# A change to a kernel

A Trainium2 kernel in Tile. Each change is traced through the code before it is run; then its result is given, and at the end why.

## The inputs

From the reference program:

~~~python
kernel_name = 'mk_adj_resnorm_d2_adj_128_ddecc1'
def setup_inputs(seed: int = 0):
    np.random.seed(seed)
    _w = jnp.asarray
    def _rec_inputs():
        import jax
        import jax.numpy as jnp
        _gk = jax.random.key(seed)
        x = -0.0005207 + 1.001 * jax.random.normal(jax.random.fold_in(_gk, 1), (3327, 128), jnp.float32)
        _a = jax.random.bernoulli(jax.random.fold_in(_gk, 2), 0.00120228, (3327, 3327))
        _a = jnp.logical_or(_a, jnp.eye(3327, dtype=bool))
        _af = _a.astype(jnp.float32)
        _af = _af * jax.random.uniform(jax.random.fold_in(_gk, 3), (3327, 3327), jnp.float32, 0.05, 1)
        adj = _af
        return x, adj
    x, adj = _rec_inputs()
    def _L0_gnn_setup():
        import jax, jax.numpy as jnp
        import numpy as np
        N = 16384
        IN_DIM = 128
        OUT_DIM = 128
        def _message(X, A, W):
            deg = jnp.sum(A, axis=1, keepdims=True)
            A_norm = A / jnp.where(deg > 0, deg, 1.0)
            return A_norm @ X @ W
        key = jax.random.key(seed)
        k1, k2, k3, k4 = jax.random.split(key, 4)
        X = jax.random.normal(k1, (N, IN_DIM), dtype=jnp.float32)
        A = jax.random.uniform(k2, (N, N), dtype=jnp.float32)
        W_in = jax.random.normal(k3, (IN_DIM, OUT_DIM), dtype=jnp.float32) / np.sqrt(IN_DIM)
        W_out = jax.random.normal(k4, (IN_DIM, OUT_DIM), dtype=jnp.float32) / np.sqrt(IN_DIM)
        return {'X': X, 'A': A, 'W_in': W_in, 'W_out': W_out}
    _L0_gnn_all = _L0_gnn_setup()
    _L0_gnn_in = {k: v for k, v in _L0_gnn_all.items() if k in ('W_in', 'W_out', )}
    del _L0_gnn_all
    def _L1_gnn_setup():
        import jax, jax.numpy as jnp
        import numpy as np
        N = 1024
        D = 128
        H = 8
        key = jax.random.key(seed)
        ks = jax.random.split(key, 7)
        s = (D * H) ** (-0.5)
        return {'x': jax.random.normal(ks[0], (N, D), dtype=jnp.float32), 'spatial_encoding': jax.random.normal(ks[1], (N, N), dtype=jnp.float32), 'edge_encoding': jax.random.normal(ks[2], (N, N), dtype=jnp.float32), 'Wq': jax.random.normal(ks[3], (D * H, D), dtype=jnp.float32) * s, 'Wk': jax.random.normal(ks[4], (D * H, D), dtype=jnp.float32) * s, 'Wv': jax.random.normal(ks[5], (D * H, D), dtype=jnp.float32) * s, 'Wo': jax.random.normal(ks[6], (D, D * H), dtype=jnp.float32) * s}
    _L1_gnn_all = _L1_gnn_setup()
    _L1_gnn_in = {k: v for k, v in _L1_gnn_all.items() if k in ('Wq', 'Wk', 'Wv', 'Wo', )}
    del _L1_gnn_all
    return {
        "x": x,
        "adj": adj,
        "L0_gnn_W_in": _L0_gnn_in["W_in"],
        "L0_gnn_W_out": _L0_gnn_in["W_out"],
        "L1_gnn_Wq": _L1_gnn_in["Wq"],
        "L1_gnn_Wk": _L1_gnn_in["Wk"],
        "L1_gnn_Wv": _L1_gnn_in["Wv"],
        "L1_gnn_Wo": _L1_gnn_in["Wo"],
    }
~~~

## The kernel

This version passes the check below. Parts that the changes do not touch are left out, as marked.

~~~python
from contextlib import ExitStack
import concourse.bass as bass
import concourse.tile as tile
from concourse import mybir
from concourse._compat import with_exitstack
from concourse.bass import ds
from concourse.masks import make_identity
F32 = mybir.dt.float32
BF16 = mybir.dt.bfloat16
U32 = mybir.dt.uint32
I32 = mybir.dt.int32
AF = mybir.ActivationFunctionType
ALU = mybir.AluOpType
AX = mybir.AxisListType
ENG = mybir.EngineType
PSUM = bass.MemoryType.PSUM
DRAM = bass.MemoryType.DRAM
P = 128
N = 3327
NT = 26
NP = NT * P
D = 128
H = 8
HEADS = D
G = NP * D
NB = 512
BLOCKS = [(n0, min(NB, N - n0)) for n0 in range(0, N, NB)]
GH = 4
NG = HEADS // GH
PARTS = 3
QROWS = [0, 0, 0, 1, 1, 2]
KROWS = [(0, 3), (3, 2), (5, 1)]
KR = 8 * len(QROWS)
VW = H + 1
CW = 10
SLOTS = 16
EPS = 1e-5
LOWEST = -3.0e38
MW = 1024
THIRD = N // 3
STRIPE = 26
PACE = 4
LEAD = 34
def bank_cuts(width):
    return [(c, min(NB, width - c)) for c in range(0, width, NB)]
@with_exitstack
def gnn_layers(ctx: ExitStack, tc: tile.TileContext, x, adj, adjt, w_in, w_out, wq, wk, wv, wo, out):
    nc = tc.nc
    const = ctx.enter_context(tc.tile_pool(name="const", bufs=1))
    dram = ctx.enter_context(tc.tile_pool(name="dram", bufs=1, space=DRAM))
    ident = const.tile([P, P], F32, name="ident")
    make_identity(nc, ident)
    eps = const.tile([P, 1], F32, name="eps")
    nc.vector.memset(eps, EPS)
    x1 = const.tile([P, NT, D], F32, name="x1")
    near = const.tile([P, NT, SLOTS], U32, name="near")
    weight = const.tile([P, NT, SLOTS], F32, name="weight")
    gain = const.tile([P, NT, SLOTS], F32, name="gain")
    bad = const.tile([1, 1], I32, name="bad")
    q_d = dram.tile([PARTS * H, G + N], BF16, name="q_d")
    k_d = dram.tile([PARTS * H, G], BF16, name="k_d")
    v_d = dram.tile([G, VW], F32, name="v_d")
    qf_d = dram.tile([G, H], F32, name="qf_d")
    kf_d = dram.tile([G, H], F32, name="kf_d")
    kn_d = dram.tile([N, HEADS * H], F32, name="kn_d")
    vn_d = dram.tile([N, HEADS * H], F32, name="vn_d")
    ones_d = dram.tile([2, NP], BF16, name="ones_d")
    negmax_d = dram.tile([NG * len(BLOCKS), 2, GH * NB], BF16, name="negmax_d")
    flatmax_d = dram.tile([2, G], BF16, name="flatmax_d")
    o_d = dram.tile([H + 1, G], F32, name="o_d")
    near_d = dram.tile([G, CW], F32, name="near_d")
    def layernorm(rows, stats, small, dst):
        nt = rows.shape[1]
        for t in range(nt):
            st = small.tile([P, nc.vector.BN_STATS_DIM], F32, name="st")
            nc.vector.bn_stats(st, rows[:, t, :])
            nc.vector.bn_aggr(stats[:, t, :], st)
        std = small.tile([P, nt], F32, name="std")
        nc.scalar.activation(std, stats[:, :, 1], AF.Sqrt, bias=eps)
        rstd = small.tile([P, nt], F32, name="rstd")
        nc.vector.reciprocal(rstd, std)
        for t in range(nt):
            nc.vector.tensor_scalar(
                dst(t), rows[:, t, :], stats[:, t, 0:1], rstd[:, t : t + 1], op0=ALU.subtract, op1=ALU.mult
            )
    with ExitStack() as c0:
        keep = c0.enter_context(tc.tile_pool(name="keep", bufs=1))
        x0 = keep.tile([P, NT, D], F32, name="x0")
        nc.sync.dma_start(x0, x.rearrange("(t p) d -> p t d", p=P))
        ws = {}
        for name, w, width in (("w_in", w_in, D), ("w_out", w_out, D), ("wq", wq, H * D), ("wk", wk, H * D), ("wv", wv, H * D)):
            ws[name] = keep.tile([P, width], F32, name=name)
            nc.gpsimd.dma_start(ws[name], w)
        x1t = keep.tile([P, NP], F32, name="x1t")
        with ExitStack() as c1:
            big = c1.enter_context(tc.tile_pool(name="big", bufs=1))
            rows = c1.enter_context(tc.tile_pool(name="rows", bufs=6))
            small = c1.enter_context(tc.tile_pool(name="small", bufs=2))
            unread = big.tile([P, N], BF16, name="unread")
            count = big.tile([P, NT], F32, name="count")
            below = big.tile([P, NT], F32, name="below")
            top_w = big.tile([P, NT, 3 * 8], F32, name="top_w")
            top_at = big.tile([P, NT, 3 * 8], U32, name="top_at")
            slot = big.tile([P, NT, SLOTS], U32, name="slot")
            recip, yt = {}, {}
            with tc.tile_pool(name="ps_acc", bufs=1, space=PSUM) as ps_acc:
                for name, a, other in (("out", adj, "in"), ("in", adjt, "out")):
                    acc = ps_acc.tile([P, len(BLOCKS), NB], F32, name="acc")
                    deg = big.tile([P, NT], F32, name=f"deg_{other}")
                    for t in range(NT):
                        a_t = rows.tile([P, N], F32, name="a_t")
                        (nc.sync, nc.scalar)[t % 2].dma_start(a_t, a[t * P : (t + 1) * P, :])
                        nc.scalar.activation(unread, a_t, AF.Copy, accum_out=deg[:, t : t + 1])
                        for b, (n0, w) in enumerate(BLOCKS):
                            nc.tensor.matmul(acc[:, b, :w], x0[:, t, :], a_t[:, n0 : n0 + w], start=t == 0, stop=t == NT - 1)
                        if name == "in":
                            nc.scalar.activation(unread, a_t, AF.Relu, scale=-1.0, accum_out=below[:, t : t + 1])
                            continue
                        nc.scalar.activation(unread, a_t, AF.Sign, accum_out=count[:, t : t + 1])
                        for c in range(3):
# ... lines 121 to 125 left out
                        rest = small.tile([P, 3 * 8], F32, name="rest")
# ... lines 127 to 129 left out
                    yt[name] = big.tile([P, NP], F32, name=f"yt_{name}")
# ... lines 131 to 133 left out
                    pos = big.tile([P, NT], F32, name=f"pos_{other}")
                    nc.vector.scalar_tensor_tensor(pos, deg, 0.0, deg, op0=ALU.is_gt, op1=ALU.mult)
                    recip[other] = big.tile([P, NT], F32, name=f"recip_{other}")
                    nc.vector.scalar_tensor_tensor(recip[other], deg, 0.0, pos, op0=ALU.is_le, op1=ALU.add)
                    nc.vector.reciprocal(recip[other], recip[other])
            where = big.tile([P, NT, SLOTS], F32, name="where")
            slot_f = big.tile([P, NT, SLOTS], F32, name="slot_f")
            nc.vector.tensor_copy(slot_f, slot)
            at_f = big.tile([P, NT, 3 * 8], F32, name="at_f")
# ... lines 143 to 145 left out
            place = big.tile([P, 3 * 8], F32, name="place")
            for c in range(3 * 8):
                nc.gpsimd.memset(place[:, c : c + 1], float(c))
            for t0 in range(0, NT, 2):
                these = slice(t0, t0 + 2)
                shape = [P, 2, SLOTS, 3 * 8]
                hit = small.tile(shape, F32, name="hit")
# ... lines 153 to 159 left out
                nc.vector.tensor_reduce(where[:, these, :], hit, axis=AX.X, op=ALU.add)
            nc.vector.tensor_scalar(where, where, float(N - 1), None, op0=ALU.min)
            nc.vector.tensor_copy(near, where)
            with tc.tile_pool(name="ps_mix", bufs=2, space=PSUM) as ps_mix:
                for t in range(NT):
                    for name in ("in", "out"):
                        mix = ps_mix.tile([P, D], F32, name=f"mix_{name}")
                        nc.tensor.matmul(mix, yt[name][:, t * P : (t + 1) * P], ws[f"w_{name}"], start=True, stop=True)
                        nc.vector.scalar_tensor_tensor(
                            x0[:, t, :], mix, recip[name][:, t : t + 1], x0[:, t, :], op0=ALU.mult, op1=ALU.add
                        )
                stats = big.tile([P, NT, 2], F32, name="stats")
                layernorm(x0, stats, small, lambda t: x1[:, t, :])
                for t0 in range(0, NT, 4):
                    tr = ps_mix.tile([P, 4, P], F32, name="tr")
                    n = min(4, NT - t0)
                    for t in range(n):
                        nc.tensor.transpose(tr[:, t, :], x1[:, t0 + t, :], ident)
                    nc.scalar.copy(x1t[:, t0 * P : (t0 + n) * P], tr[:, :n, :])
                over = small.tile([P, NT], F32, name="over")
                used = small.tile([P, NT, SLOTS], F32, name="used")
                nc.vector.tensor_scalar(used, weight, 0.0, None, op0=ALU.is_gt)
                nc.vector.tensor_reduce(over, used, axis=AX.X, op=ALU.add)
                nc.vector.tensor_tensor(over, over, count, op=ALU.not_equal)
                nc.vector.tensor_add(over, over, below)
                nc.vector.tensor_tensor(used[:, :, 1:], where[:, :, 1:], where[:, :, : SLOTS - 1], op=ALU.is_equal)
                nc.vector.tensor_mul(used[:, :, 1:], used[:, :, 1:], weight[:, :, 1:])
                twice = small.tile([P, NT], F32, name="twice")
                nc.vector.tensor_reduce(twice, used[:, :, 1:], axis=AX.X, op=ALU.max)
                nc.vector.tensor_add(over, over, twice)
                most = small.tile([P, 1], F32, name="most")
                nc.vector.reduce_max(most, over, axis=AX.X)
                mark = small.tile([P, 1], F32, name="mark")
                nc.vector.tensor_scalar(mark, most, 0.0, None, op0=ALU.is_gt)
                ones = small.tile([P, 1], F32, name="ones")
                nc.vector.memset(ones, 1.0)
                marks = ps_mix.tile([1, 1], F32, name="marks", bufs=1)
                nc.tensor.matmul(marks, mark, ones, start=True, stop=True)
                nc.vector.tensor_copy(bad, marks)
        with ExitStack() as c1:
            stage = c1.enter_context(tc.tile_pool(name="stage", bufs=2))
            vbuf = c1.enter_context(tc.tile_pool(name="vbuf", bufs=1))
            ps_pr = c1.enter_context(tc.tile_pool(name="ps_pr", bufs=4, space=PSUM))
            ones = vbuf.tile([2, NP], BF16, name="ones")
            nc.gpsimd.memset(ones, 1.0)
            nc.gpsimd.dma_start(ones_d, ones)
            nc.gpsimd.dma_start(flatmax_d[:, HEADS * N :], ones[:, : G - HEADS * N])
            zeros = vbuf.tile([1, G - HEADS * N, CW], F32, name="zeros")
            nc.gpsimd.memset(zeros, 0.0)
            nc.gpsimd.dma_start(near_d[HEADS * N :, :].rearrange("(o g) w -> o g w", o=1), zeros)
            nc.gpsimd.dma_start(
                o_d[:, HEADS * N :].rearrange("(o h) g -> o h g", o=1),
                zeros.rearrange("p g w -> p (g w)")[:, : (H + 1) * (G - HEADS * N)].rearrange("p (h g) -> p h g", h=H + 1),
            )
            v_sb = [vbuf.tile([P, D, VW], F32, name=f"v_sb{i}") for i in range(2)]
            for v in v_sb:
                nc.gpsimd.memset(v, 1.0)
            for t in range(NT):
                g = slice(t * P * D, (t + 1) * P * D)
                for name in ("wq", "wk", "wv"):
                    pr = ps_pr.tile([P, H * D], F32, name="pr")
                    for c, w in bank_cuts(H * D):
                        nc.tensor.matmul(pr[:, c : c + w], x1t[:, t * P : (t + 1) * P], ws[name][:, c : c + w], start=True, stop=True)
                    if name == "wv":
                        v = v_sb[t % 2]
                        nc.vector.tensor_copy(v[:, :, :H], pr.rearrange("p (c h) -> p c h", h=H))
                        nc.gpsimd.dma_start(v_d[g, :].rearrange("(p c) w -> p c w", p=P), v)
                        continue
                    full = stage.tile([P, H, D], F32, name=f"{name}_full")
                    nc.scalar.mul(full.rearrange("p h c -> p (h c)"), pr, 0.5 * D**-0.5 if name == "wq" else 1.0)
                    flat = stage.tile([P, D, H], F32, name=f"{name}_flat")
                    nc.gpsimd.tensor_copy(flat, full.rearrange("p h c -> p c h"))
                    nc.sync.dma_start((qf_d if name == "wq" else kf_d)[g, :].rearrange("(p c) h -> p c h", p=P), flat)
                    sb = stage.tile([P, PARTS, H, D], BF16, name=f"{name}_sb")
                    left = stage.tile([P, H, D], F32, name=f"{name}_left")
                    nc.scalar.copy(sb[:, 0], full)
                    nc.vector.tensor_sub(left, full, sb[:, 0])
                    nc.scalar.copy(sb[:, 1], left)
                    nc.vector.tensor_sub(sb[:, 2], left, sb[:, 1])
                    nc.sync.dma_start(
                        (q_d if name == "wq" else k_d)[:, g].rearrange("r (p c) -> p r c", p=P),
                        sb.rearrange("p a h c -> p (a h) c"),
                    )
            nc.scalar.activation(gain, weight, AF.Exp, scale=-2.0)
            nc.vector.tensor_scalar(gain, gain, -1.0, 1.0, op0=ALU.mult, op1=ALU.add)
    with ExitStack() as c1:
        fixed = c1.enter_context(tc.tile_pool(name="fixed", bufs=1))
        load = c1.enter_context(tc.tile_pool(name="load", bufs=2))
        work = c1.enter_context(tc.tile_pool(name="work", bufs=2))
        probs = c1.enter_context(tc.tile_pool(name="probs", bufs=16))
        side = c1.enter_context(tc.tile_pool(name="side", bufs=1))
        ps_e = c1.enter_context(tc.tile_pool(name="ps_e", bufs=3, space=PSUM))
        ps_m = c1.enter_context(tc.tile_pool(name="ps_m", bufs=2, space=PSUM))
        ps_o = c1.enter_context(tc.tile_pool(name="ps_o", bufs=1, space=PSUM))
        k_st = [fixed.tile([P, GH, NP], BF16, name=f"k_st{i}") for i in range(2)]
        for k in k_st:
            for j in range(GH):
                nc.sync.dma_start(k[KR : KR + 2, j, :], ones_d)
        def load_group(g):
            k = k_st[g % 2]
            heads = k_d[:, g * GH * N : g * GH * N + GH * N]
            for base in (0, 64):
                for slot, parts in KROWS:
                    r = base + H * slot
                    nc.sync.dma_start(
                        k[r : r + H * parts, :, :N], heads[: H * parts].rearrange("r (j n) -> r j n", j=GH)
                    )
            v4 = load.tile([P, GH, NT, VW], F32, name="v4")
            for j in range(GH):
                at = (g * GH + j) * N
                nc.sync.dma_start(v4[:, j, :, :], v_d[at : at + NP, :].rearrange("(p t) w -> p t w", t=NT))
            return k, v4
        def load_queries(g, b):
            n0, w = BLOCKS[b]
            wp = -(-w // P) * P
            q = load.tile([P, GH, NB], BF16, name="q_st", bufs=5)
            at = g * GH * N + n0
            for base in (0, 64):
                for slot, part in enumerate(QROWS):
                    r = base + H * slot
                    src = q_d[part * H : (part + 1) * H, at : at + GH * N].rearrange("h (j n) -> h j n", j=GH)
                    nc.sync.dma_start(q[r : r + H, :, :wp], src[:, :, :wp])
            return q
        groups, queries = {}, {}
        def group_of(g):
            if g not in groups:
                groups[g] = load_group(g)
            return groups[g]
        def queries_of(g, b):
            if (g, b) not in queries:
                queries[g, b] = load_queries(g, b)
            return queries[g, b]
        def maxima():
            for g in range(NG):
                for b, (n0, w) in enumerate(BLOCKS):
                    ntl = -(-w // P)
                    k, _ = group_of(g)
                    q = queries_of(g, b)
                    if b == 3 and g + 1 < NG:
                        group_of(g + 1)
                    if b + 1 < len(BLOCKS) or g + 1 < NG:
                        queries_of(g + (b + 1) // len(BLOCKS), (b + 1) % len(BLOCKS))
                    mx = work.tile([P, NB // P, GH, 4], F32, name="mx")
                    for i in range(ntl):
                        for j in range(GH):
                            for c in range(3):
                                yield (k, q, i, [(j, c * MW), (j, c * MW + NB)], NB, mx[:, i, j, c : c + 1])
                        yield (k, q, i, [(j, 3 * MW) for j in range(GH)], N - 3 * MW, mx[:, i, :, 3])
                    nm = work.tile([P, GH, NB // P], F32, name="nm")
                    nc.vector.tensor_reduce(
                        nm[:, :, :ntl], mx[:, :ntl].rearrange("p i j c -> p j i c"), axis=AX.X, op=ALU.max, negate=True
                    )
                    two = work.tile([P, 2, GH, NB // P], BF16, name="two")
                    if ntl < NB // P:
                        nc.vector.memset(two, 0.0)
                    nc.vector.tensor_copy(two[:, 0, :, :ntl], nm[:, :, :ntl])
                    nc.vector.tensor_sub(two[:, 1, :, :ntl], nm[:, :, :ntl], two[:, 0, :, :ntl])
                    turned = work.tile([P, 32], BF16, name="turned")
                    nc.vector.transpose(turned, two.rearrange("p a j i -> p (a j i)"))
                    chunk = negmax_d[g * len(BLOCKS) + b]
                    for s in range(4):
                        nc.sync.dma_start(
                            chunk.rearrange("a (j i s n) -> s (a j i) n", j=GH, s=4, n=32)[s],
                            turned[32 * s : 32 * s + 32, :],
                        )
                    nc.sync.dma_start(q[KR : KR + 2, :, :], chunk.rearrange("a (j n) -> a j n", j=GH))
                    nc.sync.dma_start(
                        flatmax_d[:, g * GH * N : (g + 1) * GH * N].rearrange("a (j n) -> a j n", j=GH)[:, :, n0 : n0 + w],
                        chunk.rearrange("a (j n) -> a j n", j=GH)[:, :, :w],
                    )
        def max_products(item):
            k, q, i, cols, width, dst = item
            m = ps_m.tile([P, MW], F32, name="m")
            step = MW // len(cols)
            for n, (j, c0) in enumerate(cols):
                nc.tensor.matmul(
                    m[:, n * step : n * step + width],
                    q[64 : 64 + KR, j, i * P : (i + 1) * P],
                    k[64 : 64 + KR, j, c0 : c0 + width],
                    start=True,
                    stop=True,
                )
                if n == len(cols) // 2 - 1:
                    yield
            src = m.rearrange("p (n c) -> p n c", c=step)[:, :, :width]
            if len(cols) == 2:
                src = m
            nc.vector.tensor_reduce(dst, src, axis=AX.X, op=ALU.max)
            yield
        def by_node():
            for n0 in range(0, N, STRIPE):
                n = min(STRIPE, N - n0)
                for flat, table in ((kf_d, kn_d), (v_d[:, :H], vn_d)):
                    nc.sync.dma_start(
                        table[n0 : n0 + n, :].rearrange("n (d h) -> d n h", h=H),
                        flat[: HEADS * N, :].rearrange("(d n) h -> d n h", n=N)[:, n0 : n0 + n, :],
                    )
                    yield
        def neighbours():
            wanted = [(table, t, i) for t in range(NT) for table in (kn_d, vn_d) for i in range(SLOTS)]
            gathered = []
            def gather():
                while wanted and len(gathered) < 3:
                    table, t, i = wanted.pop(0)
                    rows = side.tile([P, HEADS, H], F32, name="near_rows", bufs=4)
                    nc.gpsimd.indirect_dma_start(
                        rows.rearrange("p d h -> p (d h)"), None, table, bass.IndirectOffsetOnAxis(ap=near[:, t, i : i + 1], axis=0)
                    )
                    gathered.append(rows)
                return gathered.pop(0)
            def cuts(t):
                last = min(P, N - t * P)
                return [(0, P)] if last == P else [(0, 112), (112, last - 112)]
            def load(t):
                qn = side.tile([P, HEADS, H], F32, name="qn", bufs=2)
                nodes = qf_d[: HEADS * N, :].rearrange("(d n) h -> n d h", n=N)
                if len(cuts(t)) > 1:
                    nc.gpsimd.memset(qn, 0.0)
                for p0, np_ in cuts(t):
                    nc.sync.dma_start(qn[p0 : p0 + np_], nodes[t * P + p0 : t * P + p0 + np_])
                return qn
            def store(t, acc):
                nodes = near_d[: HEADS * N, :].rearrange("(d n) w -> n d w", n=N)
                for p0, np_ in cuts(t):
                    nc.sync.dma_start(nodes[t * P + p0 : t * P + p0 + np_], acc[p0 : p0 + np_])
            qn = load(0)
            stored = None
            for t in range(NT):
                s = side.tile([P, SLOTS, HEADS], F32, name="s")
                for i in range(SLOTS):
                    kg = gather()
                    prod = side.tile([P, HEADS, H], F32, name="prod", bufs=2)
                    nc.gpsimd.tensor_mul(prod, qn, kg)
                    half = side.tile([P, HEADS, H // 2], F32, name="half")
                    nc.gpsimd.tensor_add(half, prod[:, :, :4], prod[:, :, 4:])
                    quarter = side.tile([P, HEADS, H // 4], F32, name="quarter")
                    nc.gpsimd.tensor_add(quarter, half[:, :, :2], half[:, :, 2:])
                    nc.gpsimd.tensor_add(s[:, i, :], quarter[:, :, 0], quarter[:, :, 1])
                    nc.gpsimd.tensor_scalar(s[:, i, :], s[:, i, :], weight[:, t, i : i + 1], 1.0, op0=ALU.add, op1=ALU.mult)
                    if i == SLOTS // 2 and stored:
                        store(*stored)
                    yield
                yield
                acc = side.tile([P, HEADS, CW], F32, name="acc", bufs=2)
                top = side.tile([P, HEADS], F32, name="top")
# ... lines 405 to 411 left out
                sums = side.tile([P, SLOTS // 2, HEADS], F32, name="prod", bufs=2)
# ... lines 413 to 419 left out
                for i in range(SLOTS):
# ... lines 421 to 424 left out
                    else:
                        prod = side.tile([P, HEADS, H], F32, name="prod", bufs=2)
# ... lines 427 to 431 left out
        stream = maxima()
        beside = (x for stage in (by_node(), neighbours()) for x in stage)
        with tc.manual_schedule(engines={ENG.PE, ENG.Activation, ENG.DVE, ENG.Pool, ENG.SP}):
            def run_items(n):
                for _ in range(n):
                    item = next(stream, None)
                    if item is not None:
                        yield from max_products(item)
            for _ in run_items(2 * LEAD):
                pass
            o = ps_o.tile([P, NB], F32, name="o")
            nc.vector.memset(o, 0.0)
            waiting = []
            def products(now, half):
                if not waiting or waiting[0][0] > now - 2:
                    return
                _, (g, v4, t, pt, e, n0), parts = waiting[0]
                if t == 0 and half == 0:
                    return
                c, w = parts.pop(0)
                for j in range(GH):
                    nc.tensor.matmul(
                        o[32 * j : 32 * j + VW, c : c + w],
                        v4[:pt, j, t, :],
                        e[j][:pt, c : c + w],
                        start=t == 0,
                        stop=t == NT - 1,
                    )
                if t == NT - 1:
                    o_sb = work.tile([P, NB], F32, name="o_sb")
                    nc.scalar.copy(o_sb[:, :w], o[:, :w])
                    for j in range(GH):
                        at = (g * GH + j) * N + n0
                        nc.sync.dma_start(o_d[:, at : at + w], o_sb[32 * j : 32 * j + H + 1, :w])
                if not parts:
                    waiting.pop(0)
            total = 0
            for g in range(NG):
                for b, (n0, w) in enumerate(BLOCKS):
                    k, v4 = group_of(g)
                    q = queries_of(g, b)
                    per = 1 if w == NB else 2
                    for t in range(NT):
                        pt = P if t < NT - 1 else P - (NP - N)
                        e = []
                        for half in range(2):
                            m = run_items(1 if per == 1 or half == 0 else 0)
                            for j0 in range(half * 2, half * 2 + 2, per):
                                bank = ps_e.tile([P, per, NB // per], F32, name="e_ps")
                                for j in range(per):
                                    next(m, None)
                                    nc.tensor.matmul(
                                        bank[:pt, j, :w],
                                        k[: KR + 2, j0 + j, t:N:NT],
                                        q[: KR + 2, j0 + j, :w],
                                        start=True,
                                        stop=True,
                                    )
                                es = probs.tile([P, per, NB // per], F32, name="es")
                                nc.scalar.activation(es[:pt, :, :w], bank[:pt, :, :w], AF.Exp, scale=2.0)
                                e += [es[:, j, :] for j in range(per)]
                            for _ in m:
                                pass
                            products(total, half)
                        size = NB // 2 if 0 < t < NT - 1 else NB
                        waiting.append((total, (g, v4, t, pt, e, n0), [(c, min(size, w - c)) for c in range(0, w, size)]))
                        total += 1
                        if total % PACE == 0:
                            next(beside, None)
            while waiting:
                products(total + 2, 1)
            for _ in beside:
                pass
    def last(c1, quotients):
        keep = c1.enter_context(tc.tile_pool(name="keep3", bufs=1))
        load = c1.enter_context(tc.tile_pool(name="load3", bufs=3))
        small = c1.enter_context(tc.tile_pool(name="small3", bufs=2))
        ps_t = c1.enter_context(tc.tile_pool(name="ps_t3", bufs=2, space=PSUM))
        ps_y = c1.enter_context(tc.tile_pool(name="ps_y", bufs=2, space=PSUM))
        wo_sb = keep.tile([P, H, D], F32, name="wo_sb")
        nc.scalar.dma_start(wo_sb, wo)
        x2 = keep.tile([P, NT, D], F32, name="x2")
        nc.vector.memset(x2[:, NT - 1, :], 0.0)
        for t in range(NT):
            pt = P if t < NT - 1 else P - (NP - N)
            o_t = load.tile([P, H + 1, D], F32, name="o_t")
            nc.sync.dma_start(o_t[:pt], o_d[:, t * P * D : (t * P + pt) * D].rearrange("h (p c) -> p h c", c=D))
            quotients(load, small, t, pt, o_t)
            tr = ps_t.tile([P, H, P], F32, name="tr")
            for h in range(H):
                nc.tensor.transpose(tr[:, h, :pt], o_t[:pt, h, :], ident[:pt, :pt])
            ot = load.tile([P, H, P], F32, name="ot")
            nc.scalar.copy(ot[:, :, :pt], tr[:, :, :pt])
            y = ps_y.tile([P, D], F32, name="y")
            for h in range(H):
                nc.tensor.matmul(y[:pt], ot[:, h, :pt], wo_sb[:, h, :], start=h == 0, stop=h == H - 1)
            nc.vector.tensor_add(x2[:pt, t, :], x1[:pt, t, :], y[:pt])
        stats = keep.tile([P, NT, 2], F32, name="stats3")
        y_sb = keep.tile([P, NT, D], F32, name="y_sb")
        layernorm(x2, stats, small, lambda t: y_sb[:, t, :])
        whole = N // P
        nc.sync.dma_start(out[: whole * P, :].rearrange("(t p) d -> p t d", p=P), y_sb[:, :whole, :])
        nc.scalar.dma_start(out[whole * P :, :], y_sb[: N - whole * P, whole, :])
    def divide(small, pt, o_t):
        rs = small.tile([P, D], F32, name="rs")
        nc.vector.reciprocal(rs[:pt], o_t[:pt, H, :])
        nc.vector.tensor_mul(o_t[:pt, :H, :], o_t[:pt, :H, :], rs[:pt, None, :].to_broadcast([pt, H, D]))
    def joined(load, small, t, pt, o_t):
        g = slice(t * P * D, (t * P + pt) * D)
        c_t = load.tile([P, 2, D], BF16, name="c_t")
        nc.sync.dma_start(c_t[:pt], flatmax_d[:, g].rearrange("a (p c) -> p a c", c=D))
        n_t = load.tile([P, D, CW], F32, name="n_t")
        nc.sync.dma_start(n_t[:pt], near_d[g, :].rearrange("(p c) w -> p c w", c=D))
        gap = small.tile([P, D], F32, name="gap")
        nc.vector.tensor_add(gap[:pt], n_t[:pt, :, CW - 1], c_t[:pt, 0, :])
        nc.vector.tensor_add(gap[:pt], gap[:pt], c_t[:pt, 1, :])
        up = small.tile([P, D], F32, name="up")
        nc.vector.tensor_scalar_max(up[:pt], gap[:pt], 0.0)
        down = small.tile([P, D], F32, name="down")
# ... lines 551 to 553 left out
        more = load.tile([P, H + 1, D], F32, name="more")
# ... lines 555 to 570 left out
def general_stacks(nc, load, q_d, k_d, at, n0, w):
    k4 = load.tile([P, 2, NP], BF16, name="k4")
    q4 = load.tile([P, 2, NB], BF16, name="q4")
    for j in range(GH):
        r0, y = 64 * (j % 2), j // 2
        for slot, parts in KROWS:
            r = r0 + H * slot
            nc.sync.dma_start(k4[r : r + H * parts, y, :], k_d[: H * parts, ds(at + j * N, NP)])
        for slot, part in enumerate(QROWS):
            r = r0 + H * slot
            nc.sync.dma_start(q4[r : r + H, y, :w], q_d[part * H : (part + 1) * H, ds(at + j * N + n0, w)])
    return k4, q4
@with_exitstack
def general_maxima(ctx, tc, adj, q_d, k_d, ident, dram):
    nc = tc.nc
    negmax_d = dram.tile([2, G], BF16, name="general_negmax_d")
    adj_pool = ctx.enter_context(tc.tile_pool(name="g_adj", bufs=1))
    load = ctx.enter_context(tc.tile_pool(name="g_load", bufs=2))
    work = ctx.enter_context(tc.tile_pool(name="g_work", bufs=2))
    ps_s = ctx.enter_context(tc.tile_pool(name="g_ps_s", bufs=3, space=PSUM))
    ps_t = ctx.enter_context(tc.tile_pool(name="g_ps_t", bufs=2, space=PSUM))
    cuts = [(m0, min(MW, N - m0)) for m0 in range(0, N, MW)]
    for n0, w in BLOCKS:
        ntl = -(-w // P)
        a_n = adj_pool.tile([P, NB // P, N], F32, name="a_n")
        for i in range(ntl):
            nc.sync.dma_start(a_n[:, i, :], adj[n0 + i * P : n0 + (i + 1) * P, :])
        with tc.For_i(0, NG, 1) as it:
            k4, q4 = general_stacks(nc, load, q_d, k_d, it * (GH * N), n0, ntl * P)
            mx = work.tile([P, GH, ntl, len(cuts)], F32, name="mx")
            for i in range(ntl):
                for c, (m0, mw) in enumerate(cuts):
                    for j in range(GH):
                        r = slice(64 * (j % 2), 64 * (j % 2) + KR)
                        s = ps_s.tile([P, MW], F32, name="s")
# ... lines 606 to 613 left out
                        full = work.tile([P, MW], F32, name="full")
# ... lines 615 to 624 left out
            nm = work.tile([P, GH * ntl], F32, name="nm")
            nc.vector.tensor_reduce(nm, mx.rearrange("p j i c -> p (j i) c"), axis=AX.X, op=ALU.max, negate=True)
            tr = ps_t.tile([GH * ntl, P], F32, name="tr")
            nc.tensor.transpose(tr, nm, ident)
            two = [work.tile([GH * ntl, P], BF16, name=f"two{a}") for a in range(2)]
# ... lines 630 to 646 left out
def general_sums(ctx, tc, adjt, q_d, k_d, v_d, ones_d, negmax_d, o_d):
    nc = tc.nc
    adj_pool = ctx.enter_context(tc.tile_pool(name="g_adjt", bufs=1))
    load = ctx.enter_context(tc.tile_pool(name="g_load2", bufs=2))
    probs = ctx.enter_context(tc.tile_pool(name="g_probs", bufs=6))
    work = ctx.enter_context(tc.tile_pool(name="g_work2", bufs=2))
    ps_s = ctx.enter_context(tc.tile_pool(name="g_ps_s2", bufs=3, space=PSUM))
    ps_o = ctx.enter_context(tc.tile_pool(name="g_ps_o", bufs=2, space=PSUM))
    for n0, w in BLOCKS:
        a_m = adj_pool.tile([P, NT, NB], F32, name="a_m")
# ... lines 657 to 660 left out
        with tc.For_i(0, NG, 1) as it:
            k4, q4 = general_stacks(nc, load, q_d, k_d, it * (GH * N), n0, w)
            v4 = load.tile([P, GH, NT, VW], F32, name="v4")
# ... lines 664 to 669 left out
            o = ps_o.tile([P, NB], F32, name="o")
            pending = None
            for t in range(NT + 1):
                now = []
                if t < NT:
                    pt = P if t < NT - 1 else P - (NP - N)
                    for j0 in range(0, GH, 2):
                        s = ps_s.tile([P, 2, NB], F32, name="s")
# ... lines 678 to 680 left out
                        e = probs.tile([P, 2, NB], F32, name="e")
# ... lines 682 to 694 left out
            o_sb = work.tile([P, NB], F32, name="o_sb")
# ... lines 696 to 699 left out
def kernel(x, adj, L0_gnn_W_in, L0_gnn_W_out, L1_gnn_Wq, L1_gnn_Wk, L1_gnn_Wv, L1_gnn_Wo):
    import numpy as np
    import concourse.bacc as bacc
    from concourse.bass_utils import run_bass_kernel_spmd
    def padded(a):
        full = np.zeros((NP, a.shape[1]), a.dtype)
        full[:N] = a
        return full
    def by_component(w):
        return np.asarray(w).reshape(D, H, D).transpose(2, 1, 0).reshape(D, H * D)
    adj = np.asarray(adj)
# ... lines 711 to 723 left out
    args = [nc.dram_tensor(k, v.shape, mybir.dt.from_np(v.dtype), kind="ExternalInput").ap() for k, v in arrays.items()]
    out = nc.dram_tensor("out_dram", (N, D), F32, kind="ExternalOutput").ap()
# ... lines 726 to 730 left out
~~~

## The check

Each version is built for the chip and then run in the instruction-level simulator with its race detector on. The run must end, and the outputs must be finite and agree with the reference within bounds. A version can fail by a data race, a semaphore race, a deadlock, NaN or inf, wrong values, a read of memory that it has not written, or a refusal by the build. The simulator fills memory that was never written with NaN and refuses most reads of bytes that still belong to an earlier tile. Tile gives a tile its slot at its first write; tiles of one tag take their slots in the order in which the code first writes them, while other ready work may be reordered; a deadlock over slots is found when the kernel is built.

## Change 1, to the kernel above

~~~diff
--- before.py
+++ after.py
@@ -40,7 +40,9 @@
 THIRD = N // 3
 STRIPE = 26
 PACE = 4
-LEAD = 34
+LEAD = 38
+TURN = 8
+MIXED = (0, 2)
 def bank_cuts(width):
     return [(c, min(NB, width - c)) for c in range(0, width, NB)]
 @with_exitstack
@@ -59,6 +61,7 @@
     bad = const.tile([1, 1], I32, name="bad")
     q_d = dram.tile([PARTS * H, G + N], BF16, name="q_d")
     k_d = dram.tile([PARTS * H, G], BF16, name="k_d")
+    kk_d = dram.tile([2 * PARTS * H, G // 2], BF16, name="kk_d")
     v_d = dram.tile([G, VW], F32, name="v_d")
     qf_d = dram.tile([G, H], F32, name="qf_d")
     kf_d = dram.tile([G, H], F32, name="kf_d")
@@ -214,6 +217,27 @@
             v_sb = [vbuf.tile([P, D, VW], F32, name=f"v_sb{i}") for i in range(2)]
             for v in v_sb:
                 nc.gpsimd.memset(v, 1.0)
+            def mixed_keys(t, full):
+                pairs = full.rearrange("p h (c a) -> p h c a", a=2)
+                both = stage.tile([P, 2, H, D // 2], F32, name="both")
+                nc.gpsimd.tensor_add(both[:, 0], pairs[:, :, :, 0], pairs[:, :, :, 1])
+                nc.gpsimd.tensor_sub(both[:, 1], pairs[:, :, :, 0], pairs[:, :, :, 1])
+                sb = stage.tile([P, 2, PARTS, H, D // 2], BF16, name="both_sb")
+                left = stage.tile([P, 2, H, D // 2], F32, name="both_left")
+                nc.scalar.mul(sb[:, :, 0], both, 0.5)
+                nc.vector.scalar_tensor_tensor(left, both, 0.5, sb[:, :, 0], op0=ALU.mult, op1=ALU.subtract)
+                nc.scalar.copy(sb[:, :, 1], left)
+                nc.vector.tensor_sub(sb[:, :, 2], left, sb[:, :, 1])
+                for head in range(HEADS):
+                    if head % GH not in MIXED:
+                        continue
+                    r0 = max(head * N // D, t * P)
+                    r1 = min((head * N + MW - 1) // D + 1, (t + 1) * P)
+                    if r0 < r1:
+                        nc.sync.dma_start(
+                            kk_d[:, r0 * D // 2 : r1 * D // 2].rearrange("r (p c) -> p r c", p=r1 - r0),
+                            sb[r0 - t * P : r1 - t * P].rearrange("p s a h c -> p (s a h) c"),
+                        )
             for t in range(NT):
                 g = slice(t * P * D, (t + 1) * P * D)
                 for name in ("wq", "wk", "wv"):
@@ -232,6 +256,8 @@
                     nc.sync.dma_start((qf_d if name == "wq" else kf_d)[g, :].rearrange("(p c) h -> p c h", p=P), flat)
                     sb = stage.tile([P, PARTS, H, D], BF16, name=f"{name}_sb")
                     left = stage.tile([P, H, D], F32, name=f"{name}_left")
+                    if name == "wk":
+                        mixed_keys(t, full)
                     nc.scalar.copy(sb[:, 0], full)
                     nc.vector.tensor_sub(left, full, sb[:, 0])
                     nc.scalar.copy(sb[:, 1], left)
@@ -258,16 +284,25 @@
         def load_group(g):
             k = k_st[g % 2]
             heads = k_d[:, g * GH * N : g * GH * N + GH * N]
-            for base in (0, 64):
-                for slot, parts in KROWS:
+            for slot, parts in KROWS:
+                src = heads[: H * parts].rearrange("r (j n) -> r j n", j=GH)
+                for base, n0 in ((0, 0), (64, MW)):
                     r = base + H * slot
-                    nc.sync.dma_start(
-                        k[r : r + H * parts, :, :N], heads[: H * parts].rearrange("r (j n) -> r j n", j=GH)
-                    )
+                    nc.sync.dma_start(k[r : r + H * parts, :, n0:N], src[:, :, n0:])
+                for j in range(GH):
+                    if j not in MIXED:
+                        nc.sync.dma_start(k[r : r + H * parts, j, :MW], src[:, j, :MW])
+                        continue
+                    at = (g * GH + j) * N // 2
+                    for s in range(2):
+                        nc.sync.dma_start(
+                            k[r : r + H * parts, j, s * NB : (s + 1) * NB],
+                            kk_d[s * PARTS * H : s * PARTS * H + H * parts, at : at + NB],
+                        )
             v4 = load.tile([P, GH, NT, VW], F32, name="v4")
             for j in range(GH):
                 at = (g * GH + j) * N
-                nc.sync.dma_start(v4[:, j, :, :], v_d[at : at + NP, :].rearrange("(p t) w -> p t w", t=NT))
+                nc.sync.dma_start(v4[:, j, :, :], v_d[at : at + NP, :].rearrange("(t p) w -> p t w", p=P))
             return k, v4
         def load_queries(g, b):
             n0, w = BLOCKS[b]
@@ -303,35 +338,55 @@
                     for i in range(ntl):
                         for j in range(GH):
                             for c in range(3):
-                                yield (k, q, i, [(j, c * MW), (j, c * MW + NB)], NB, mx[:, i, j, c : c + 1])
-                        yield (k, q, i, [(j, 3 * MW) for j in range(GH)], N - 3 * MW, mx[:, i, :, 3])
-                    nm = work.tile([P, GH, NB // P], F32, name="nm")
-                    nc.vector.tensor_reduce(
-                        nm[:, :, :ntl], mx[:, :ntl].rearrange("p i j c -> p j i c"), axis=AX.X, op=ALU.max, negate=True
-                    )
-                    two = work.tile([P, 2, GH, NB // P], BF16, name="two")
-                    if ntl < NB // P:
-                        nc.vector.memset(two, 0.0)
-                    nc.vector.tensor_copy(two[:, 0, :, :ntl], nm[:, :, :ntl])
-                    nc.vector.tensor_sub(two[:, 1, :, :ntl], nm[:, :, :ntl], two[:, 0, :, :ntl])
-                    turned = work.tile([P, 32], BF16, name="turned")
-                    nc.vector.transpose(turned, two.rearrange("p a j i -> p (a j i)"))
-                    chunk = negmax_d[g * len(BLOCKS) + b]
-                    for s in range(4):
-                        nc.sync.dma_start(
-                            chunk.rearrange("a (j i s n) -> s (a j i) n", j=GH, s=4, n=32)[s],
-                            turned[32 * s : 32 * s + 32, :],
-                        )
-                    nc.sync.dma_start(q[KR : KR + 2, :, :], chunk.rearrange("a (j n) -> a j n", j=GH))
-                    nc.sync.dma_start(
-                        flatmax_d[:, g * GH * N : (g + 1) * GH * N].rearrange("a (j n) -> a j n", j=GH)[:, :, n0 : n0 + w],
-                        chunk.rearrange("a (j n) -> a j n", j=GH)[:, :, :w],
-                    )
+                                yield from turn()
+                                banks = [(j, c * MW), (j, c * MW + NB)]
+                                yield (k, q, i, banks, NB, mx[:, i, j, c : c + 1], c == 0 and j in MIXED)
+                        yield from turn()
+                        yield (k, q, i, [(j, 3 * MW) for j in range(GH)], N - 3 * MW, mx[:, i, :, 3], False)
+                    late.append([1, lowest, (g, b, q, mx)])
+            for _ in range(TURN + 2):
+                yield from turn()
+                yield None
+        late = []
+        def turn():
+            for entry in late:
+                entry[0] -= 1
+            while late and late[0][0] < 0:
+                _, part, args = late.pop(0)
+                part(*args)
+            return ()
+        def lowest(g, b, q, mx):
+            ntl = -(-BLOCKS[b][1] // P)
+            nm = work.tile([P, GH, NB // P], F32, name="nm")
+            nc.vector.tensor_reduce(
+                nm[:, :, :ntl], mx[:, :ntl].rearrange("p i j c -> p j i c"), axis=AX.X, op=ALU.max, negate=True
+            )
+            two = work.tile([P, 2, GH, NB // P], BF16, name="two")
+            if ntl < NB // P:
+                nc.gpsimd.memset(two, 0.0)
+            nc.gpsimd.tensor_copy(two[:, 0, :, :ntl], nm[:, :, :ntl])
+            nc.gpsimd.tensor_sub(two[:, 1, :, :ntl], nm[:, :, :ntl], two[:, 0, :, :ntl])
+            late.append([TURN, to_queries, (g, b, q, two)])
+        def to_queries(g, b, q, two):
+            n0, w = BLOCKS[b]
+            turned = work.tile([P, 32], BF16, name="turned")
+            nc.vector.transpose(turned, two.rearrange("p a j i -> p (a j i)"))
+            chunk = negmax_d[g * len(BLOCKS) + b]
+            for s in range(4):
+                nc.sync.dma_start(
+                    chunk.rearrange("a (j i s n) -> s (a j i) n", j=GH, s=4, n=32)[s],
+                    turned[32 * s : 32 * s + 32, :],
+                )
+            nc.sync.dma_start(q[KR : KR + 2, :, :], chunk.rearrange("a (j n) -> a j n", j=GH))
+            nc.sync.dma_start(
+                flatmax_d[:, g * GH * N : (g + 1) * GH * N].rearrange("a (j n) -> a j n", j=GH)[:, :, n0 : n0 + w],
+                chunk.rearrange("a (j n) -> a j n", j=GH)[:, :, :w],
+            )
         def max_products(item):
-            k, q, i, cols, width, dst = item
+            k, q, i, cols, width, dst, mixed = item
             m = ps_m.tile([P, MW], F32, name="m")
             step = MW // len(cols)
-            for n, (j, c0) in enumerate(cols):
+            for n, (j, c0) in enumerate(cols[::-1] if mixed else cols):
                 nc.tensor.matmul(
                     m[:, n * step : n * step + width],
                     q[64 : 64 + KR, j, i * P : (i + 1) * P],
@@ -340,11 +395,18 @@
                     stop=True,
                 )
                 if n == len(cols) // 2 - 1:
+                    if mixed:
+                        size = work.tile([P, NB], F32, name="size")
+                        nc.scalar.activation(size, m[:, :NB], AF.Abs)
                     yield
-            src = m.rearrange("p (n c) -> p n c", c=step)[:, :, :width]
-            if len(cols) == 2:
-                src = m
-            nc.vector.tensor_reduce(dst, src, axis=AX.X, op=ALU.max)
+            if mixed:
+                larger = work.tile([P, NB], F32, name="larger")
+                nc.vector.tensor_tensor_reduce(
+                    larger, size, m[:, NB:], scale=1.0, scalar=LOWEST, op0=ALU.add, op1=ALU.max, accum_out=dst
+                )
+            else:
+                src = m if len(cols) == 2 else m.rearrange("p (n c) -> p n c", c=step)[:, :, :width]
+                nc.vector.tensor_reduce(dst, src, axis=AX.X, op=ALU.max)
             yield
         def by_node():
             for n0 in range(0, N, STRIPE):
@@ -482,7 +544,7 @@
                                     next(m, None)
                                     nc.tensor.matmul(
                                         bank[:pt, j, :w],
-                                        k[: KR + 2, j0 + j, t:N:NT],
+                                        k[: KR + 2, j0 + j, t * P : t * P + pt],
                                         q[: KR + 2, j0 + j, :w],
                                         start=True,
                                         stop=True,
~~~

### Trace

1. The diff, hunk by hunk.
   - Constants: `LEAD` goes from 34 to 38, and `TURN = 8` and `MIXED = (0, 2)` are new.
   - DRAM: `kk_d` [48, G/2] bf16 is new.
   - `mixed_keys` adds tiles `both`, `both_sb` and `both_left` in pool `stage`, plus writes to `kk_d`. It is called for `wk`.
   - `load_group` gives partitions 64 and up a different first 1024 columns for j in `MIXED`. `v4` changes from "(p t)" to "(t p)".
   - `maxima` hands its tail to `late`, `turn`, `lowest` and `to_queries`, with ten closing turns. Some work moves to Pool.
   - `max_products` gains a mixed branch with work tiles `size` and `larger`.
   - The exp product reads keys `t * P : t * P + pt` in place of `t:N:NT`.

2. Does `kk_d` hold aligned pairs? Flat index head*3327+n is paired as (even, odd). Heads g*4+0 and g*4+2 are even, so head*3327 is even and `at = ... * N // 2` is exact. Head 0 needs rows 0..7, and r0=0, r1=1023//128+1=8. Head 2 starts at 6654: rows 51..59, with r1=7677//128+1=60. Head 126 starts at 419202: rows 3275 to 3283, inside tile t=25. Clipping by `max` and `min` covers a head that straddles two tiles. Each read of 512 pairs lies in written rows, and no two heads share a row.

3. Do the row orders match? The source is "p (s a h) c" with 48 rows, and the target view is [rows, 48, 64]. `load_group` reads `s * 24 : s * 24 + H * parts`, that is, parts a=0.. of half s. After the inner `base` loop r is 64 + H*slot, so the j loop writes the upper copy. Base 0 gets 0:N and base 64 gets 1024:N plus the first 1024 columns piecewise. Every column that is read is written.

4. Is the maximum right? Half 0 is (a+b)/2 and half 1 is (a-b)/2. With `cols[::-1]`, `m[:, :512]` holds the difference products and `m[:, 512:]` the sum products. Abs of the first plus the second is max(q·a, q·b). `tensor_tensor_reduce` reads `size` from SBUF and `m` from PSUM, one PSUM input, which the Trainium skill's PSUM page allows. ScalarE reads bank 0 of `m` while TensorE writes bank 1. Separate banks do not collide.

5. Do keys and values agree in the exp product? Lane p of tile t is key t*128+p, and `v4[p, j, t]` is `v_d[at + t*128 + p]`. The last tile has pt = 127: 25*128+127 = 3327. For head 127 the read ends at 422529+3328 = 425857, below G = 425984. This agrees.

6. Space in the main phase, bytes per partition: const 18880, `k_st` 53248, load 27968, work 2*(2496+4096) = 13184, probs 32768, printed side tiles 54784. The sum is 200832 against about 212,800. The elided lines of `neighbours` may add tiles and are not visible. In the projection phase the addition is 2*14 KiB, for a total near 180 KiB.

7. When does `to_queries` run? After a block's last item is yielded and the generator is resumed, `late.append([1, lowest, ...])` runs. Let turn 1 be the next `turn()` call.
   - Turn 1: 1 becomes 0; the test is `< 0`, so nothing runs.
   - Turn 2: -1, `lowest` runs and appends [8, to_queries] after the decrement loop has finished.
   - Turn 3: 7. Turn 6: 4. Turn 10: 0, nothing runs.
   - Turn 11: -1, `to_queries` runs.

   So eleven turns are needed.

8. Block 0, first trip: 4*13 = 52 items, numbered 0..51. Turn 1 belongs to item 52 and turn 11 to item 62. `run_items(2 * LEAD)` consumes items 0..75 before the first exp matmul, so the max rows of block 0 are written in time. In a middle block at start S, the write comes at item S+62, while the exp block starts with S+76 consumed. For a short block of 26 items it comes at S+36, also early enough whenever another group follows.

9. The last block, g=31, b=6: after its 26 items the nested loops end, then `for _ in range(TURN + 2)` gives 10 turns. Does an eleventh `turn()` exist anywhere? The calls are before each c item, before the 3*MW item, and in this closing loop. There is no next item, and `run_items` only calls `next(stream, None)`, which returns None once the generator has ended. From step 7, turn 10 leaves the entry at 0. `to_queries(31, 6, q, two)` is therefore never called.

10. What misses its writer? `load_queries` writes q partitions r..r+7 for base 0 and 64 and six slots: 0..47 and 64..111. Partitions 48 and 49 (`KR : KR + 2`) are written only by the DMA in `to_queries`. The exp matmul for (31, 6) reads `q[: KR + 2, j0 + j, :w]`, partitions 0..49 and columns 0..254. Those bytes in rows 48 and 49 belong to an earlier `q_st` tile, since 224 blocks rotate through 5 slots. The new tile has never written them. The ranges of `flatmax_d` for heads 124..127, nodes 3072..3326, are also unwritten. `joined` loads `flatmax_d`, but that comes later.

11. Could something fail sooner? For `q_st`, at exp block b the stream has reached at most b+2 and loaded b+3: four live tiles against five slots. `k_st` for g+1 is rewritten at item 156 of group g, when exps are at position 80 of g, so g-1 is finished. `mx` has two buffers; `lowest` for block b is issued at turn 2 of block b+1, before block b+2's first write. `two` is written and transposed once per block. PSUM stays at 4+3+1 = 8 banks. The visible order shows no slot cycle.

12. Weighing: the mixed key scheme, the layout change and the steady-state timing hold. The closing loop falls one turn short, on every schedule, because this is trace-time counting. The forecast is that the exp product of the last block reads max rows in `q` that its tile never wrote, a stale or unwritten read. The missing `flatmax_d` range is second.

Verdict before the run: it reads memory that it has not written, or goes out of bounds (chance of passing: 4 in 100).

### Result

The version read memory that it had not written, or went out of bounds.

~~~text
RuntimeError: Attempt to read data for sbuf tensor q_st_197115 (id: 29044) accessed memory that's potentially conflicting with
  - q_st_192611 (line 310, id: 28413)
~~~

## Trying a fix

Steps 7, 9 and 10 found it: `q_st_197115` is likely the tile of block (31, 6), whose rows 48 and 49 still belong to `q_st_192611`, because `range(TURN + 2)` stops one turn before `to_queries`. A repair can supply the eleventh turn, which also fills `flatmax_d`.

~~~diff
--- before.py
+++ after.py
@@ -345,5 +345,5 @@
                         yield (k, q, i, [(j, 3 * MW) for j in range(GH)], N - 3 * MW, mx[:, i, :, 3], False)
                     late.append([1, lowest, (g, b, q, mx)])
-            for _ in range(TURN + 2):
+            for _ in range(TURN + 3):
                 yield from turn()
                 yield None
~~~

The eleventh closing turn falls at stream position S+36, as for every earlier short block, while the exp block (31, 6) starts with S+76 consumed. The rows are therefore written before they are read, and `flatmax_d` is complete. No tile tag or space is added. The remaining risk is a fault in `last` or in the values that the stopped run never reached; the traced mixed-key arithmetic makes that small. Chance of passing: 88 in 100.

The patched version passed the check.

The pass confirms that the missing eleventh turn was the fault; the version was not run on a chip. The patch cures it: `to_queries` is now issued for the last block, with no order added beyond its own and nothing of the change given up. By the same count, appending `to_queries` with `TURN - 1`, or draining until `late` is empty, would also issue it; neither was run. That the tile is the one of block (31, 6) rests on the count; the message gives no block.

## Why change 1 failed

The rule that decides the case is that, for most reads, a tile's bytes must be written by that tile before they are read; it comes from the check's description. `load_queries` leaves the two maxima rows to `to_queries`. Before the change, `maxima` issued that write directly after each block's items, so no block depended on later turns. A chip would be harmed too (not run): the exp products would take whatever those rows held.

The trace in hindsight. The forecast was right, by the real cause. Step 9 decided it, on step 7's count, and step 10 named the bytes and the read.

The space sum of step 6 recounts, though it sets aside the left-out lines of `neighbours`. The second fault, the unwritten `flatmax_d` range, is mended by the same turn, since `to_queries` writes it; step 10's use of it rests on the printed part of `joined`. The pass of the patched version also supports, in the simulator only, the steps on paired keys, slots, space and PSUM banks.

To carry over. When work is deferred by a countdown over later loop trips, count the turns the last trip still gets, including the turn spent at zero under a `< 0` test and the re-append of a second stage. Then check that the drain loop supplies them all.
